# A change to a kernel

A Trainium2 kernel in Tile. Each change is traced through the code before it is run; then its result is given, and at the end why.

## The reference

~~~python
import numpy as np
import jax
import jax.numpy as jnp
def _softmax(x, axis=-1):
    return jax.nn.softmax(x, axis=axis)
def _gelu(x):
    return jax.nn.gelu(x, approximate=True)
def _silu(x):
    return jax.nn.silu(x)
def _sigmoid(x):
    return jax.nn.sigmoid(x)
def _layernorm(x, axis=-1, eps=1e-05):
    m = jnp.mean(x, axis=axis, keepdims=True)
    v = jnp.var(x, axis=axis, keepdims=True)
    return (x - m) / jnp.sqrt(v + eps)
def _scatter_add(tgt, idx, src, axis=0):
    return tgt.at[idx].add(src)
def _segment_sum(src, seg, n):
    return jax.ops.segment_sum(src, seg, n)
kernel_name = 'mk_adaln_d1_jaxref_r4_ba4b26'
def setup_inputs(seed: int=0):
    np.random.seed(seed)
    _w = jnp.asarray
    def _L0_attn_setup():
        import jax, jax.numpy as jnp
        import numpy as np
        NUM_HEADS = 16
        key = jax.random.key(seed)
        k1, k2, k3, k4 = jax.random.split(key, 4)
        B, N, D = (4, 512, 256)
        inputs = jax.random.normal(k1, (B, N, D), dtype=jnp.float32)
        w_in = jax.random.normal(k2, (3 * D, D), dtype=jnp.float32) * D ** (-0.5)
        w_out = jax.random.normal(k3, (D, D), dtype=jnp.float32) * D ** (-0.5)
        b_out = jax.random.normal(k4, (D,), dtype=jnp.float32) * 0.02
        return {'inputs': inputs, 'w_in': w_in, 'w_out': w_out, 'b_out': b_out}
    _L0_attn_in = _L0_attn_setup()
    def _L0_ffn_setup():
        import jax, jax.numpy as jnp
        import numpy as np
        DIM = 256
        def _reference_tuple_inner(x, W_r, W_k, W_v, mu_r, mu_k):
            B, T, C = x.shape
            x_prev = jnp.concatenate([jnp.zeros((B, 1, C), x.dtype), x[:, :-1, :]], axis=1)
            xr = mu_r * x + (1.0 - mu_r) * x_prev
            xk = mu_k * x + (1.0 - mu_k) * x_prev
            r = jax.nn.sigmoid(jnp.einsum('btc,dc->btd', xr, W_r))
            k = jnp.einsum('btc,dc->btd', xk, W_k)
            k_act = jnp.square(jax.nn.relu(k))
            out = r * jnp.einsum('btc,dc->btd', k_act, W_v)
            new_state = x[:, -1, :]
            return (out, new_state)
        key = jax.random.key(seed)
        ks = jax.random.split(key, 6)
        B, T, C = (8, 512, DIM)
        x = jax.random.normal(ks[0], (B, T, C), dtype=jnp.float32)
        s = 1.0 / np.sqrt(C)
        W_r = jax.random.uniform(ks[1], (C, C), jnp.float32, -s, s)
        W_k = jax.random.uniform(ks[2], (C, C), jnp.float32, -s, s)
        W_v = jax.random.uniform(ks[3], (C, C), jnp.float32, -s, s)
        mu_r = jax.random.uniform(ks[4], (C,), jnp.float32)
        mu_k = jax.random.uniform(ks[5], (C,), jnp.float32)
        return {'x': x, 'W_r': W_r, 'W_k': W_k, 'W_v': W_v, 'mu_r': mu_r, 'mu_k': mu_k}
    _L0_ffn_in = _L0_ffn_setup()
    _L0_c = _w((lambda *s: np.random.randn(*s).astype(np.float32) * 0.05)(8, 256))
    _L0_wmod = _w((lambda *s: np.random.randn(*s).astype(np.float32) * 0.05)(256, 6 * 256) * 256 ** (-0.5))
    _d = {'L0_attn_inputs': _L0_attn_in['inputs'], 'L0_attn_w_in': _L0_attn_in['w_in'], 'L0_attn_w_out': _L0_attn_in['w_out'], 'L0_attn_b_out': _L0_attn_in['b_out'], 'L0_ffn_W_r': _L0_ffn_in['W_r'], 'L0_ffn_W_k': _L0_ffn_in['W_k'], 'L0_ffn_W_v': _L0_ffn_in['W_v'], 'L0_ffn_mu_r': _L0_ffn_in['mu_r'], 'L0_ffn_mu_k': _L0_ffn_in['mu_k'], 'L0_c': _L0_c, 'L0_wmod': _L0_wmod}
    _x0 = _d['L0_attn_inputs']
    _d['L0_attn_inputs'] = jax.random.normal(jax.random.fold_in(jax.random.key(seed), 1), (8, 1024, 256), dtype=_x0.dtype)
    del _x0
    return _d
def reference(L0_attn_inputs, L0_attn_w_in, L0_attn_w_out, L0_attn_b_out, L0_ffn_W_r, L0_ffn_W_k, L0_ffn_W_v, L0_ffn_mu_r, L0_ffn_mu_k, L0_c, L0_wmod):
    def _L0_attn_ref(inputs, w_in, w_out, b_out):
        import jax, jax.numpy as jnp
        import numpy as np
        NUM_HEADS = 16
        B, N, D = inputs.shape
        H = NUM_HEADS
        Hd = D // H
        qkv = jnp.einsum('bnd,ed->bne', inputs, w_in)
        q, k, v = jnp.split(qkv, 3, axis=-1)
        q = q.reshape(B, N, H, Hd).transpose(0, 2, 1, 3)
        k = k.reshape(B, N, H, Hd).transpose(0, 2, 1, 3)
        v = v.reshape(B, N, H, Hd).transpose(0, 2, 1, 3)
        scores = jnp.einsum('bhqd,bhkd->bhqk', q, k) * Hd ** (-0.5)
        causal = jnp.triu(jnp.ones((N, N), dtype=bool), k=1)
        scores = jnp.where(causal, -jnp.inf, scores)
        attn = jax.nn.softmax(scores, axis=-1)
        out = jnp.einsum('bhqk,bhkd->bhqd', attn, v)
        out = out.transpose(0, 2, 1, 3).reshape(B, N, D)
        return jnp.einsum('bnd,ed->bne', out, w_out) + b_out
    def _L0_ffn_ref(x, W_r, W_k, W_v, mu_r, mu_k):
        import jax, jax.numpy as jnp
        import numpy as np
        DIM = 256
        def _reference_tuple_inner(x, W_r, W_k, W_v, mu_r, mu_k):
            B, T, C = x.shape
            x_prev = jnp.concatenate([jnp.zeros((B, 1, C), x.dtype), x[:, :-1, :]], axis=1)
            xr = mu_r * x + (1.0 - mu_r) * x_prev
            xk = mu_k * x + (1.0 - mu_k) * x_prev
            r = jax.nn.sigmoid(jnp.einsum('btc,dc->btd', xr, W_r))
            k = jnp.einsum('btc,dc->btd', xk, W_k)
            k_act = jnp.square(jax.nn.relu(k))
            out = r * jnp.einsum('btc,dc->btd', k_act, W_v)
            new_state = x[:, -1, :]
            return (out, new_state)
        return _reference_tuple_inner(x, W_r, W_k, W_v, mu_r, mu_k)[0]
    x = L0_attn_inputs
    mod = (_silu(L0_c) @ L0_wmod).reshape(L0_c.shape[0], 6, 1, -1)
    sa, ca, ga, sb, cb, gb = (mod[:, 0], mod[:, 1], mod[:, 2], mod[:, 3], mod[:, 4], mod[:, 5])
    ga = (2 * (ga >= 0) - 1) * jnp.maximum(jnp.abs(ga), 0.25)
    gb = (2 * (gb >= 0) - 1) * jnp.maximum(jnp.abs(gb), 0.25)
    h = _layernorm(x, axis=-1) * (1 + ca) + sa
    x = x + ga * _L0_attn_ref(h, L0_attn_w_in, L0_attn_w_out, L0_attn_b_out)
    h = _layernorm(x, axis=-1) * (1 + cb) + sb
    x = x + gb * _L0_ffn_ref(h, L0_ffn_W_r, L0_ffn_W_k, L0_ffn_W_v, L0_ffn_mu_r, L0_ffn_mu_k)
    return x
_drawn_inputs = setup_inputs
def setup_inputs(seed=0):
    import zlib
    import numpy as np
    out = dict(_drawn_inputs(seed))
    spreads = {}
    factors = {'L0_attn_b_out': 25.454,
     'L0_ffn_W_r': 8.0,
     'L0_ffn_W_k': 3.02,
     'L0_ffn_W_v': 2.769,
     'L0_ffn_mu_r': 8.0,
     'L0_ffn_mu_k': 5.006}
    for name, (base, spread) in spreads.items():
        noise = np.random.default_rng([zlib.crc32(name.encode()), seed]).standard_normal(out[name].shape)
        drawn = base * np.exp(spread * noise) if base else spread * noise
        out[name] = jnp.asarray(drawn.astype(out[name].dtype))
    for name, factor in factors.items():
        out[name] = (out[name] * factor).astype(out[name].dtype)
    return out
~~~

## The kernel

This version passes the check below. Parts that the changes do not touch are left out, as marked.

~~~python
from contextlib import ExitStack
import concourse.bass as bass
import concourse.tile as tile
from concourse import mybir
from concourse.masks import make_identity
from concourse._compat import with_exitstack
F32 = mybir.dt.float32
AF = mybir.ActivationFunctionType
ALU = mybir.AluOpType
AX = mybir.AxisListType
PSUM = bass.MemoryType.PSUM
P = 128
B, N, D = 8, 1024, 256
H, HD = 16, 16
DC = D // P
CW = 512
NC = N // CW
NT = CW // P
HG = 4
NG = H // HG
ST = 32
SP = 8
EPS = 1e-5
SCALE = HD**-0.5
MASKED = -1e30
VW = H * (HD + 1) + ST - HD - 1
KEPT = 4
STEPS = {
    "a": [(0, 0, True)],
    "b": [(0, 3, True), (0, 1, True)],
    "c": [(0, 2, True), (1, 2, True)],
    "d": [(1, 3, True), (1, 1, True)],
    "e": [(1, 0, True)],
    **{i: [(1, i, False)] for i in range(NT)},
    "f": [(0, 1, True)],
    "g": [(0, 2, True), (0, 3, True)],
    "h": [(1, 1, True)],
    "i": [(1, 2, True), (1, 3, True)],
}
WHOLE = tuple(range(NT))
ORDER = ("a", "b", "c", "d", "e", *WHOLE)
ORDER_S = ("a", 0, "b", "e", "c", "d", 1, 2, 3)
FIRST, LAST = ("a", "f", "g"), ("e", "h", "i")
LAG = 9
PIECES = {0: NT, 1: 2 * NT}
GROUPS = {
    "c": (0, ("a", "b", "c"), True),
    "e": (1, ("c", "d", "e"), False),
    1: (1, (0, 1), False),
    3: (1, (2, 3), True),
}
GROUPS_APART = {
    "g": (0, FIRST, True),
    1: (1, (0, 1), False),
    3: (1, (2, 3), False),
    "i": (1, LAST, True),
}
@with_exitstack
def adaln_block(
    ctx: ExitStack,
    tc: tile.TileContext,
    x: bass.AP,
    wqk: bass.AP,
    wv: bass.AP,
    wo: bass.AP,
    b_out: bass.AP,
    w_r: bass.AP,
    w_k: bass.AP,
    w_v: bass.AP,
    mu_r: bass.AP,
    mu_k: bass.AP,
    cT: bass.AP,
    wmod: bass.AP,
    out: bass.AP,
):
    nc = tc.nc
    const = ctx.enter_context(tc.tile_pool(name="const", bufs=1))
    sb = ctx.enter_context(tc.tile_pool(name="sb", bufs=1))
    dram = ctx.enter_context(tc.tile_pool(name="dram", bufs=1, space=bass.MemoryType.DRAM))
    ps_t = ctx.enter_context(tc.tile_pool(name="ps_t", bufs=4, space=PSUM))
    ps_s = ctx.enter_context(tc.tile_pool(name="ps_s", bufs=2, space=PSUM))
    def bank(name):
        return ps_t.tile([P, CW], F32, tag="t", name=name)
    late = [False]
    def bank_apart(name):
        if late[0]:
            return ps_s.tile([P, 2, CW], F32, tag="s", name=name)[:, 0, :]
        return bank(name)
    issued = {}
    strict = [False]
    start = [False]
    class InOrder:
        def __init__(self, engine, always=False):
            self.engine, self.always = engine, always
        def __getattr__(self, name):
            f = getattr(self.engine, name)
            def g(*args, **kwargs):
                made = f(*args, **kwargs)
                if self.always or strict[0] or start[0]:
                    before = issued.get(id(self))
                    if before:
                        tc.add_manual_dep(
                            made.ins,
                            before.name,
                            mybir.DependencyInfo(
                                mybir.DependencyClass.NoSync, mybir.DependencyReason.DATA
                            ),
                            reason="in order",
                        )
                    issued[id(self)] = made.ins
                return made
            return g
    pe, dve, act = InOrder(nc.tensor, True), InOrder(nc.vector), InOrder(nc.scalar)
    pool, sync = InOrder(nc.gpsimd), InOrder(nc.sync)
    clock = [-1]
    due = []
    def later(f, steps=1, urgent=False):
        if strict[0]:
            due.append((clock[0] + steps, not urgent, f))
        else:
            f()
    def transfers():
        some = sorted((d for d in due if d[0] <= clock[0]), key=lambda d: d[1])
        due[:] = [d for d in due if d[0] > clock[0]]
        for _, _, f in some:
            f()
    A = {(b, c): {} for b in range(B) for c in range(NC)}
    G = [dict() for _ in range(B)]
    U = [dict() for _ in range(B * NG)]
    def tokens(ap, b, c):
        return ap[b, c * CW : (c + 1) * CW, :].rearrange("(t p) d -> p t d", p=P)
    def load_xa(b, c):
        place = dict(tag="xb", bufs=3) if (b, c) == (0, 1) else dict(tag="xa")
        A[b, c]["xa"] = sb.tile([P, NT, D], F32, name=f"xa{b}_{c}", **place)
        sync.dma_start(A[b, c]["xa"], tokens(x, b, c))
    load_xa(0, 0)
    def load(ap, cols, name):
        t = const.tile([P, DC, cols], F32, tag=name, name=name)
        sync.dma_start(t, ap.rearrange("(c p) e -> p c e", p=P))
        return t
    scT = load(cT, B, "scT")
    wm = []
    for n, k in enumerate((0, 1, 3, 4)):
        wm.append(sb.tile([P, DC, D], F32, tag="w", bufs=8, name=f"wm{n}"))
# ... lines 145 to 149 left out
    for c in range(DC):
        padded.append(
            sb.tile([P, 2 * H, ST], F32, tag="mix", bufs=2, name=f"padded{c}")
        )
    of_padded = wqk.rearrange("(c p) (h e) -> c p h e", p=P, e=ST)
    def load_padded(heads):
        for n in range(2):
            of = slice(n * H + heads.start, n * H + heads.stop)
            for c in range(DC):
                sync.dma_start(padded[c][:, of, :], of_padded[c, :, of, :])
# ... lines 160 to 166 left out
    wqk_sb = const.tile([P, DC, 2 * D], F32, tag="wqk_sb", name="wqk_sb")
    wv_sb = load(wv, D, "wv_sb")
    wgate = const.tile([P, DC, 2, D], F32, tag="wgate", name="wgate")
# ... lines 170 to 178 left out
    mus = const.tile([P, 2, DC], F32, tag="mus", name="mus")
    for n, mu in enumerate((mu_r, mu_k)):
        sync.dma_start(mus[:, n, :], mu.rearrange("(c p) -> p c", p=P))
    b_bc = const.tile([P, D], F32, tag="b_bc", name="b_bc")
    sync.dma_start(b_bc, b_out.partition_broadcast(P))
    ident = const.tile([P, P], F32, tag="ident", name="ident")
    make_identity(nc, ident)
    m_half = const.tile([P, NT], F32, tag="m_half", name="m_half")
    pool.memset(m_half, -0.5)
    q_of, k_of = [], []
    for u in range(KEPT):
        q_of.append(const.tile([P, N], F32, tag=f"q{u}", name=f"q{u}"))
        k_of.append(const.tile([P, N], F32, tag=f"k{u}", name=f"k{u}"))
    zero = const.tile([P, 1], F32, tag="zero", name="zero")
    one = const.tile([P, 1], F32, tag="one", name="one")
    pool.memset(zero, 0.0)
    pool.memset(one, 1.0)
    def clear_strips(u):
        act.copy(q_of[u], zero.to_broadcast([P, N]))
        act.copy(k_of[u], one.to_broadcast([P, N]))
    v_of = []
    for n in range(2 * NC):
        v_of.append(const.tile([P, NT, VW], F32, tag=f"v{n}", name=f"v{n}"))
    padded_of = [
        [
            [
                dram.tile([NC, 2 * HG, ST, CW], F32, tag=f"pad{m}{n}{half}", name=f"pad{m}{n}{half}")
# ... lines 206 to 211 left out
    def clear_dram(m, half):
        for n, of in enumerate((q_of[3], k_of[3])):
            for c in range(NC):
                sync.dma_start(padded_of[m][n][half][c, :, HD:, :], of[:, :CW])
    def clear_v(n):
        to = v_of[n].rearrange("p t e -> p (t e)")
        act.copy(to, one.to_broadcast([P, NT * VW]))
    def strips(t):
        return t.rearrange("(j s) n -> j s n", s=ST)
    def row_of(t):
        return strips(t)[:, HD, :]
    def v_tile(b, i):
        return v_of[(b * NC + i // NT) % (2 * NC)][:, i % NT]
    modT = const.tile([P, 4, DC, B], F32, tag="modT", name="modT")
    sg = const.tile([P, DC, B], F32, tag="sg", name="sg")
    def modulation(n0):
        pm = bank(f"pm{n0}")
        for n in (n0, n0 + 1):
            for f in range(DC):
                at = ((n - n0) * DC + f) * B
                for c in range(DC):
                    pe.matmul(
                        pm[:, at : at + B],
                        wm[n][:, c, f * P : (f + 1) * P],
                        scT[:, c, :],
                        start=(c == 0),
                        stop=(c == DC - 1),
                    )
        dve.tensor_copy(
            modT[:, n0 : n0 + 2].rearrange("p k f b -> p (k f b)"), pm[:, : 2 * DC * B]
        )
        dve.tensor_scalar_add(modT[:, n0 + 1], modT[:, n0 + 1], 1.0)
    SHIFT_A, SCALE_A, SHIFT_B, SCALE_B = range(4)
    gates_of = dram.tile([B, 2 * D], F32, tag="gates", name="gates")
    def gates():
# ... lines 247 to 255 left out
        both = sb.tile([B, 2, 2 * D], F32, tag="h", bufs=2, name="gates")
# ... lines 257 to 265 left out
    def rows_of_gates(b):
        G[b]["gates"] = sb.tile([P, 2 * D], F32, tag="gates", name=f"gates{b}")
        sync.dma_start(G[b]["gates"], gates_of[b, :].partition_broadcast(P))
    def fold(b, n):
        gate = G[b]["gates"]
        name, of = (("wo", wo_sb), ("wv", wfv_sb))[n]
        G[b][name] = sb.tile([P, DC, D], F32, tag=f"{name}b", bufs=2, name=f"{name}b{b}")
        for c in range(DC):
            pool.tensor_mul(G[b][name][:, c, :], of[:, c, :], gate[:, n * D : (n + 1) * D])
        if n == 0:
            G[b]["bias"] = sb.tile([P, D], F32, tag="biasb", bufs=2, name=f"biasb{b}")
            pool.tensor_mul(G[b]["bias"], b_bc, gate[:, :D])
    def statistics(xt, S, tag, half):
        if half == 0:
            S["st"] = sb.tile([P, NT, 6], F32, tag="st", bufs=2, name=f"st{tag}")
            S["mv"] = sb.tile([P, NT, 2], F32, tag="mv", bufs=2, name=f"mv{tag}")
            S["rs"] = sb.tile([P, NT], F32, tag="rs", bufs=2, name=f"rs{tag}")
            S["away"] = sb.tile([P, NT], F32, tag="away", bufs=2, name=f"away{tag}")
# ... lines 284 to 293 left out
    def normalise(xt, S, tag, half):
        if half == 0:
            S["h"] = sb.tile([P, NT, D], F32, tag="h", bufs=2, name=f"h{tag}")
# ... lines 297 to 315 left out
    def transposed(h, to, b, d, shift, scale, name):
        pt = bank(name)
        for t in range(NT):
            pe.transpose(
                pt[:, t * P : (t + 1) * P], h[:, t, d * P : (d + 1) * P], ident
            )
        by, at = modT[:, scale, d, b : b + 1], modT[:, shift, d, b : b + 1]
        if d and (shift == SHIFT_A or late[0]):
            dve.tensor_scalar(to, pt, by, at, ALU.mult, ALU.add)
        else:
            act.activation(to, pt, AF.Identity, bias=at, scale=by)
    def rows(to, lhs, rhs, ts):
        for n, t in enumerate(ts):
            for d in range(DC):
                pe.matmul(
                    to[:, n * D : (n + 1) * D],
                    lhs[:, d, t * P : (t + 1) * P],
                    rhs[:, d, :],
                    start=(d == 0),
                    stop=(d == DC - 1),
                )
    def prep(b, c):
        S = A[b, c]
        def stats(half):
            statistics(S["xa"], S, f"a{b}_{c}", half)
        def norm(half):
            normalise(S["xa"], S, f"a{b}_{c}", half)
            if half == 0:
                return
            nxt = b * NC + c + 1
            if 1 < nxt < B * NC:
                later(lambda: load_xa(nxt // NC, nxt % NC))
        def turn():
            S["hT"] = sb.tile([P, DC, CW], F32, tag="hT", bufs=2, name=f"hT{b}_{c}")
            for d in range(DC):
                name = f"pta{b}_{c}_{d}"
                transposed(S["h"], S["hT"][:, d, :], b, d, SHIFT_A, SCALE_A, name)
        def qk(n, half):
            pq = bank(f"pq{b}_{c}_{n}_{half}")
            at = n * D + half * P
            for d in range(DC):
                pe.matmul(
                    pq,
                    wqk_sb[:, d, at : at + P],
                    S["hT"][:, d, :],
                    start=(d == 0),
                    stop=(d == DC - 1),
                )
            w = sb.tile([P, CW], F32, tag="qk", bufs=3, name=f"qk{b}_{c}_{n}_{half}")
            if n == 0:
                act.mul(w, pq, SCALE)
            else:
                act.copy(w, pq)
            later(lambda: sync.dma_start(padded_of[b % 2][n][half][c, :, :HD, :], w))
        def v(t0):
            pv = bank(f"pv{b}_{c}_{t0}")
            rows(pv, S["hT"], wv_sb, (t0, t0 + 1))
            to = v_of[(b * NC + c) % (2 * NC)]
            act.copy(
                to[:, t0 : t0 + 2, : H * (HD + 1)].rearrange(
                    "p t (h e) -> p t h e", e=HD + 1
                )[:, :, :, :HD],
                pv.rearrange("p (t h e) -> p t h e", t=2, e=HD),
            )
        return dict(
            stats0=lambda: stats(0),
            stats1=lambda: stats(1),
            norm0=lambda: norm(0),
            norm1=lambda: norm(1),
            turn=turn,
            q0=lambda: qk(0, 0),
            k0=lambda: qk(1, 0),
            q1=lambda: qk(0, 1),
            k1=lambda: qk(1, 1),
            v0=lambda: v(0),
            v2=lambda: v(2),
        )
    def direct(c, n, g):
        pq = bank(f"pd{c}_{n}_{g}")
        for d in range(DC):
            pe.matmul(
                pq,
                padded[d][:, n * H + g * HG : n * H + (g + 1) * HG, :].rearrange("p h e -> p (h e)"),
                A[0, c]["hT"][:, d, :],
                start=(d == 0),
                stop=(d == DC - 1),
            )
        to = (q_of, k_of)[n][g][:, c * CW : (c + 1) * CW]
        if n == 0:
            act.mul(to, pq, SCALE)
        else:
            act.activation(to, pq, AF.Identity, bias=below)
    def to_chip(u):
        b, g = divmod(u, NG)
        for n, of in enumerate((q_of, k_of)):
            heads = slice(g % 2 * HG, (g % 2 + 1) * HG)
            sync.dma_start(
                of[u % KEPT].rearrange("p (c n) -> p c n", c=NC),
                padded_of[b % 2][n][g // 2][:, heads].rearrange("c h s n -> (h s) c n"),
            )
    def maxima(u, k, half):
        V = U[u]
        q, kk = q_of[u % KEPT], k_of[u % KEPT]
        js = (2 * half, 2 * half + 1)
        pp = ps_s.tile([P, 2, CW], F32, tag="s", name=f"pp{u}_{k}_{half}")
        parts, at = [], 0
        for c, i, diagonal in STEPS[k]:
            if ("max", c) not in V:
                V["max", c] = sb.tile(
                    [P, c + 1, HG * NT], F32, tag=f"max{c}", bufs=2, name=f"max{u}_{c}"
                )
            t = NT - 1 - i if diagonal else i
            n = (t + 1) * P if diagonal else CW
            parts.append((c, t, slice(at, at + n), diagonal))
            at += n
        def products(m):
            if m >= len(parts):
                return
            c, t, cols, diagonal = parts[m]
            q0 = c * CW + t * P
            k0 = c * CW if diagonal else 0
            for n2, j in enumerate(js):
                rs = slice(j * ST, (j + 1) * ST)
                pe.matmul(
                    pp[:, n2, cols],
                    q[rs, q0 : q0 + P],
                    kk[rs, k0 : k0 + cols.stop - cols.start],
                    start=True,
                    stop=True,
                )
        def largest():
            for c, t, cols, diagonal in parts:
                n = cols.stop - cols.start
                mx = V["max", c][:, 0 if diagonal else 1]
                to = mx.rearrange("p (j t) -> p j t", t=NT)[:, js[0] : js[0] + 2, t]
                if diagonal:
                    for n2 in range(2):
                        dve.tensor_tensor_reduce(
# ... lines 454 to 458 left out
                            op0=ALU.add,
                            op1=ALU.max,
                            accum_out=to[:, n2 : n2 + 1],
                        )
                else:
                    dve.tensor_reduce(to, pp[:, :, cols], AX.X, ALU.max)
        return products, largest
    def join(u, c):
        V = U[u]
        if c:
            mx = V["max", c]
            dve.tensor_max(mx[:, 0], mx[:, 0], mx[:, 1])
    def subtract(u, c):
        V = U[u]
        mx = V["max", c]
        pt = bank(f"pmx{u}_{c}")
        pe.transpose(pt[: HG * NT, :P], mx[:, 0], ident)
        row = sb.tile([HG * NT, P], F32, tag="mrow", name=f"mrow{u}_{c}")
        act.mul(row, pt[: HG * NT, :P], -1.0)
        to = row_of(q_of[u % KEPT])[:, c * CW : (c + 1) * CW]
        later(
            lambda: sync.dma_start(
                to.rearrange("j (t n) -> j t n", t=NT),
                row,
            ),
            urgent=True,
        )
    def parts_of(k):
        parts, at = [], 0
        for c, i, diagonal in STEPS[k]:
            lo = i * P if diagonal else 0
            parts.append((c, c * NT + i if diagonal else i, lo, slice(at, at + CW - lo)))
            at += CW - lo
        return parts, at
    def weights(u, k, half):
        diagonal = STEPS[k][0][2]
        V = U[u]
        q, kk = q_of[u % KEPT], k_of[u % KEPT]
        js = (2 * half, 2 * half + 1)
        pw = [ps_t.tile([P, CW], F32, tag="t", name=f"pw{u}_{k}_{j}") for j in js]
        parts, total = parts_of(k)
        def products(m):
            if m >= len(parts):
                return
            c, kt, lo, cols = parts[m]
            for n2, j in enumerate(js):
                rs = slice(j * ST, (j + 1) * ST)
                pe.matmul(
                    pw[n2][:, cols],
                    kk[rs, kt * P : (kt + 1) * P],
                    q[rs, c * CW + lo : (c + 1) * CW],
                    start=True,
                    stop=True,
                )
        def exponentials():
            w = sb.tile([P, 2, CW], F32, tag="w", bufs=8, name=f"w{u}_{k}_{half}")
            for n2 in range(2):
                act.activation(w[:, n2, :total], pw[n2][:, :total], AF.Exp)
            if diagonal:
                blocks = len(parts)
                apart = parts[-1][3].start or CW
                on = w.rearrange("p h (m q) -> p h m q", q=apart)[:, :, :blocks, :P]
                pool.affine_select(
                    out=on,
                    in_=on,
                    pattern=[[0, 2], [0, blocks], [1, P]],
                    compare_op=ALU.is_ge,
                    fill=0.0,
                    base=0,
                    channel_multiplier=-1,
                )
            V["w", k, half] = w
        return products, exponentials
    def groups_of(u):
        return GROUPS_APART if u >= B * NG - 2 else GROUPS
    def attend(u, k, then):
        c, steps, _ = groups_of(u)[k]
        V = U[u]
        b, g = divmod(u, NG)
        po = bank(f"po{u}_{k}")
        parts = sorted(
            ((at, *part[1:]) for at in steps for part in parts_of(at)[0] if part[0] == c),
            key=lambda part: part[2],
        )
        ws = {(at, half): V["w", at, half] for at in steps for half in range(2)}
        for m, (at, kt, lo, cols) in enumerate(parts):
            for j in range(HG):
                pe.matmul(
                    po[j * ST : (j + 1) * ST, lo:],
                    v_tile(b, kt)[:, (g * HG + j) * (HD + 1) :][:, :ST],
                    ws[at, j // 2][:, j % 2, cols],
                    start=m == 0,
                    stop=m == len(parts) - 1,
                )
        then()
        if ("o", c) not in V:
            V["o", c] = sb.tile([P, CW], F32, tag="o", bufs=3, name=f"o{u}_{c}")
            act.copy(V["o", c], po)
        elif strict[0]:
            more = sb.tile([P, CW], F32, tag="more", bufs=2, name=f"more{u}_{k}")
            act.copy(more, po)
            pool.tensor_add(V["o", c], V["o", c], more)
        else:
            dve.tensor_add(V["o", c], V["o", c], po)
    def gather(u, c):
        V = U[u]
        b, g = divmod(u, NG)
        S = A[b, c]
        if g == 0:
            S["oT"] = sb.tile([P, DC, CW], F32, tag=f"oT{c}", bufs=2, name=f"oT{b}_{c}")
        if g % 2 == 0:
            S["od"] = dram.tile([2 * HG, ST, CW], F32, tag="od", bufs=4, name=f"od{u}_{c}")
        od = S["od"][(g % 2) * HG : (g % 2 + 1) * HG]
        sync.dma_start(od.rearrange("h s n -> (h s) n"), V["o", c])
        at = (g % 2) * HG * HD
        later(
            lambda: sync.dma_start(S["oT"][at : at + HG * HD, g // 2, :], od[:, :HD, :])
        )
    def turn_sums(u, c):
        o = U[u]["o", c]
        pt = bank(f"psum{u}_{c}")
        for t in range(NT):
            pe.transpose(pt[:, t * P : (t + 1) * P], o[:, t * P : (t + 1) * P], ident)
        inv = sb.tile([P, NT, HG], F32, tag="few", bufs=2, name=f"inv{u}_{c}")
        dve.reciprocal(inv, pt.rearrange("p (t j s) -> p t j s", t=NT, s=ST)[:, :, :, HD])
        wide = sb.tile([P, NT, HG, ST], F32, tag="over", bufs=2, name=f"wide{u}_{c}")
        dve.tensor_copy(wide, inv.unsqueeze(3).to_broadcast([P, NT, HG, ST]))
        U[u]["wide", c] = wide
    def gather_last(u, c):
        o, wide = U[u]["o", c], U[u]["wide", c]
        b, g = divmod(u, NG)
        po = bank(f"pinv{u}_{c}")
        for t in range(NT):
            pe.matmul(
                po[:, t * P : (t + 1) * P],
                wide[:, t].rearrange("p j s -> p (j s)"),
                ident,
                start=True,
                stop=True,
            )
        dve.tensor_mul(o, o, po)
        def side_by_side():
            for j in range(HG):
                at = (g % 2) * HG * HD + j * HD
                queue = act if j % 2 and c and u == B * NG - 1 else sync
                queue.dma_start(
                    A[b, c]["oT"][at : at + HD, g // 2, :], o[j * ST : j * ST + HD, :]
                )
        if c:
# ... lines 608 to 610 left out
    def spread_sums(b, c, d):
        S = A[b, c]
        S["few", d] = sb.tile([2 * HG * SP, CW // SP], F32, tag="few", bufs=2, name=f"few{b}_{c}_{d}")
        sync.dma_start(S["few", d], S["od"][:, HD, :].rearrange("h (s q) -> h s q", s=SP))
    def invert(b, c, d):
        few = A[b, c]["few", d]
        dve.reciprocal(few, few)
    def write_over(b, c, d):
        S = A[b, c]
        over = dram.tile([2 * HG, CW], F32, tag="over", bufs=4, name=f"over{b}_{c}_{d}")
        sync.dma_start(over.rearrange("h (s q) -> (h s) q", s=SP), S["few", d])
        S["overs", d] = over
    def read_over(b, c, d):
        S = A[b, c]
        S["over", d] = sb.tile([P, CW], F32, tag="over", bufs=2, name=f"ov{b}_{c}_{d}")
        sync.dma_start(
            S["over", d],
            S["overs", d].unsqueeze(1).to_broadcast([2 * HG, HD, CW]),
        )
    def divide(b, c, d):
        S = A[b, c]
        pool.tensor_mul(S["oT"][:, d, :], S["oT"][:, d, :], S["over", d])
    def post(b, c):
        S = A[b, c]
        before = {}
        def load_xb():
            S["x"] = sb.tile([P, NT, D], F32, tag="xb", bufs=3, name=f"xb{b}_{c}")
            sync.dma_start(S["x"], tokens(x, b, c))
        def bias():
            for t in range(NT):
                pool.tensor_add(S["x"][:, t, :], S["x"][:, t, :], G[b]["bias"])
        def flat(t0):
            return S["x"][:, t0 : t0 + 2, :].rearrange("p t e -> p (t e)")
        def project(t0):
            py = bank_apart(f"py{b}_{c}_{t0}")
            rows(py, S["oT"], G[b]["wo"], (t0, t0 + 1))
            dve.tensor_add(flat(t0), flat(t0), py)
        def stats(half):
            statistics(S["x"], S, f"b{b}_{c}", half)
        def norm(half):
            normalise(S["x"], S, f"b{b}_{c}", half)
        def turn():
            S["h2T"] = sb.tile([P, DC, CW + 1], F32, tag="h2T", name=f"h2T{b}_{c}")
            if c == 0:
                pool.memset(S["h2T"][:, :, 0:1], 0.0)
            else:
                pool.tensor_copy(S["h2T"][:, :, 0:1], A[b, 0]["edge"])
            for d in range(DC):
                to = S["h2T"][:, d, 1:]
                transposed(S["h"], to, b, d, SHIFT_B, SCALE_B, f"ptb{b}_{c}_{d}")
        def mix():
            if c == 0:
                S["edge"] = sb.tile([P, DC, 1], F32, tag="edge", name=f"edge{b}")
                pool.tensor_copy(S["edge"], S["h2T"][:, :, CW:])
            S["step"] = sb.tile([P, DC, CW], F32, tag="step", name=f"step{b}_{c}")
            S["mix"] = sb.tile([P, DC, CW], F32, tag="mix", bufs=2, name=f"mix{b}_{c}")
            for d in range(DC):
                pool.tensor_sub(
                    S["step"][:, d, :], S["h2T"][:, d, 1:], S["h2T"][:, d, :CW]
                )
        def mixed(n, d):
            dve.scalar_tensor_tensor(
                (S["mix"], S["step"])[n][:, d, :],
                S["step"][:, d, :],
                mus[:, n, d : d + 1],
                S["h2T"][:, d, :CW],
                ALU.mult,
                ALU.add,
            )
        def receptance(t0):
            pr = bank_apart(f"pr{b}_{c}_{t0}")
            rows(pr, S["mix"], wr_sb, (t0, t0 + 1))
            name = f"r{b}_{c}_{t0}"
            if (b, c) == (B - 1, NC - 1):
                r = sb.tile([P, 2, CW], F32, tag="w", bufs=8, name=name)[:, 0, :]
            else:
                r = sb.tile([P, CW], F32, tag="r", bufs=2, name=name)
            act.activation(r, pr, AF.Tanh, scale=0.5)
            S["r", t0] = r
        def key(e):
# ... lines 691 to 699 left out
            if e == 0:
                S["ka"] = sb.tile([P, DC, CW], F32, tag="mix", bufs=2, name=f"ka{b}_{c}")
# ... lines 702 to 704 left out
        def multiplied(t0):
            S["pv", t0] = pv = bank_apart(f"pkv{b}_{c}_{t0}")
            rows(pv, S["ka"], G[b]["wv"], (t0, t0 + 1))
        def valued(t0):
            r, pv = S["r", t0], S["pv", t0]
            dve.scalar_tensor_tensor(r, r, 1.0, pv, ALU.add, ALU.mult)
            pool.tensor_add(flat(t0), flat(t0), r)
            if t0:
                later(lambda: sync.dma_start(tokens(out, b, c), S["x"]))
        def tail(other):
            def columns(half):
                return slice(half * CW // 2, (half + 1) * CW // 2)
            st = sb.tile([P, NT, 6], F32, tag="st", bufs=2, name="st_last")
            mv = sb.tile([P, NT, 2], F32, tag="mv", bufs=2, name="mv_last")
            rs = sb.tile([P, NT], F32, tag="rs", bufs=2, name="rs_last")
            away = sb.tile([P, 2], F32, tag="away", bufs=2, name="away_last")
            h = sb.tile([P, NT, D], F32, tag="h", bufs=2, name="h_last")
            h2T = sb.tile([P, DC, CW + 1], F32, tag="h2T", name="h2T_last")
            step = sb.tile([P, DC, CW], F32, tag="step", name="step_last")
            S["mix"] = sb.tile([P, DC, CW], F32, tag="mix", bufs=2, name="mix_last")
# ... lines 725 to 773 left out
                def one(n, d):
                    dve.scalar_tensor_tensor(
                        (S["mix"], step)[n][:, d, of],
                        step[:, d, of],
                        mus[:, n, d : d + 1],
                        h2T[:, d, of],
                        ALU.mult,
                        ALU.add,
                    )
# ... lines 783 to 805 left out
            def values(half):
                t0 = 2 * half
                r = S["r", t0]
                for ts in ((t0,), (t0 + 1,)) if half else ((t0, t0 + 1),):
# ... lines 810 to 818 left out
                    )
            start[0] = True
            project(0)
            normal(0)
# ... lines 823 to 827 left out
            turned(1)
            late[0] = False
            mixed_half(0)
            mixed_half(1)
            S["ka"] = sb.tile([P, DC, CW], F32, tag="mix", bufs=2, name="ka_last")
# ... lines 833 to 838 left out
            values(1)
        return dict(
            load=load_xb,
            bias=bias,
            project0=lambda: project(0),
            project2=lambda: project(2),
            stats0=lambda: stats(0),
            stats1=lambda: stats(1),
            norm0=lambda: norm(0),
            norm1=lambda: norm(1),
            turn=turn,
            mix=mix,
            mixed00=lambda: mixed(0, 0),
            mixed01=lambda: mixed(0, 1),
            mixed10=lambda: mixed(1, 0),
            mixed11=lambda: mixed(1, 1),
            receptance0=lambda: receptance(0),
            receptance2=lambda: receptance(2),
            key0=lambda: key(0),
            key1=lambda: key(1),
            multiplied0=lambda: multiplied(0),
            multiplied2=lambda: multiplied(2),
            valued0=lambda: valued(0),
            valued2=lambda: valued(2),
            value0=lambda: (multiplied(0), valued(0)),
            value2=lambda: (multiplied(2), valued(2)),
            tail=tail,
        )
    soon = []
    turns = []
    def heat():
        pt = bank_apart(f"heat{clock[0]}")
        for n in range(5):
            pe.transpose(pt[:, :P], ident, ident)
    def step(T, T1, S, now, fill):
        alone = not (T and S)
        if not S and not late[0]:
            late[0] = True
        clock[0] = now
        transfers()
        parts = []
        for half in range(2):
            if T:
                parts.append((half, weights(*T, half)))
            if S:
                parts.append((half, maxima(*S, half if alone else 1 - half)))
        for half in range(1 if alone else 2):
            some = [p for at, p in parts if alone or at == half]
            for m in range(2):
                for products, _ in some:
                    products(m)
            for _, after in some:
                after()
        while soon and soon[0][0] <= now:
            soon.pop(0)[1]()
        for f in fill:
            f()
        if not S and not fill:
            heat()
        def turned_maxima():
            while turns and turns[0][0] <= now:
                turns.pop(0)[1]()
        if T1 and T1[1] in groups_of(T1[0]):
            finish(T1, now, turned_maxima)
        turned_maxima()
        if S:
            u = S[0]
            for c, _, _ in STEPS[S[1]]:
                left[u, c] = left.get((u, c), PIECES[c]) - 1
                if left[u, c] == 0:
                    join(u, c)
                    turns.append((now + 1, lambda c=c: subtract(u, c)))
        soon.sort(key=lambda z: z[0])
    def finish(T, now, then=lambda: None):
        u, k = T
        attend(u, k, then)
        c, _, ends = groups_of(u)[k]
        if ends:
            b, g = divmod(u, NG)
            if u >= B * NG - 2:
                soon.append((now + 1, lambda: turn_sums(u, c)))
                soon.append((now + 2, lambda: gather_last(u, c)))
                return
            soon.append((now + 1, lambda: gather(u, c)))
            if g % 2:
                for n, f in enumerate((spread_sums, invert, write_over, read_over)):
                    soon.append((now + 2 + n, lambda f=f: f(b, c, g // 2)))
                soon.append((now + 7, lambda: divide(b, c, g // 2)))
    left = {}
    n_fill = NG * len(ORDER)
    y, z = B * NG - 2, B * NG - 1
    units = [(u, k) for u in range(y) for k in ORDER]
    units_s = [(u, k) for u in range(y) for k in (ORDER_S if u else ORDER)]
    order_s = [
        *units_s,
        *[(y, k) for k in (*FIRST, *WHOLE)],
        *[(z, k) for k in FIRST],
        *[(y, k) for k in LAST],
        *[(z, k) for k in (*LAST, *WHOLE)],
    ]
    order_t = [
        *units,
        *[(y, k) for k in FIRST],
        *[(z, k) for k in FIRST],
        *[(y, k) for k in (*WHOLE, *LAST)],
        *[(z, k) for k in (*WHOLE, *LAST)],
    ]
    slots, early = ([[] for _ in range(len(order_t) + LAG)] for _ in range(2))
    POST = """
    -12 x.load; -6 x.bias; 6 x.project0; 7 x.stats0; 7 y.load; 8 x.project2; 9 x.stats1; 9 x.norm0;
    10 x.norm1; 10 y.bias; 11 x.turn; 12 x.mix; 13 x.mixed00; 13 x.mixed01; 15 y.project0;
    15 x.mixed10; 16 y.stats0; 17 y.norm0; 17 y.project2; 17 x.mixed11; 18 y.stats1;
    19 x.receptance0; 19 y.norm1; 20 y.turn; 20 x.receptance2; 20 x.key0; 21 y.mix; 22 x.key1;
    22 y.mixed00; 24 x.value0; 24 y.mixed01; 25 y.mixed10; 26 y.mixed11; 26 x.value2;
    28 y.receptance0; 29 y.receptance2; 29 y.key0; 31 y.key1; 33 y.value0; 35 y.value2
    """
    POST_LAST = """
    -12 x.load; -6 x.bias; 2 x.project0; 5 x.project2; 6 x.stats0; 7 y.load; 7 x.stats1; 8 y.bias;
    8 x.norm0; 9 x.norm1; 9 y.project0; 10 x.turn; 11 x.mix; 11 y.project2; 12 x.mixed00;
    12 y.stats0; 13 x.mixed01; 13 x.mixed10; 14 x.mixed11; 14 x.receptance0; 15 x.receptance2;
    15 y.stats1; 16 y.norm0; 17 x.key0; 17 y.norm1; 18 x.key1; 18 y.turn; 19 y.mix; 20 x.value0;
    20 y.mixed00; 21 y.mixed01; 21 y.mixed10; 22 x.value2; 22 y.mixed11; 22 y.receptance0;
    23 y.receptance2; 26 y.key0; 30 y.key1; 31 y.value0; 33 y.value2
    """
    PREP = """
    -9 m.stats0; -8 m.stats1; -6 m.norm0; -4 m.norm1; -3 m.turn; -2 n.stats0; 0 n.stats1; 1 m.q0;
    2 n.norm0; 2 m.k0; 2 m.v0; 4 n.norm1; 4 m.v2; 4 m.q1; 6 n.turn; 10 m.k1; 11 n.q0; 11 n.k0;
    13 n.q1; 13 n.k1; 22 n.v0; 31 n.v2
    """
    GATES = "16 rows; 26 fold0; 34 fold1"
    START = """
    0 n.turn; 3 m.q1; 4 m.k1; 5 n.q1; 6 n.k1; 7 m.v0; 8 m.v2; 11 n.v0; 13 n.v2
    """
    PREP_FIRST = """
    6 m.stats0; 7 m.stats1; 8 m.norm0; 9 m.norm1; 10 m.turn; 11 m.q0; 11 n.stats0; 11 m.k0;
    12 n.stats1; 13 n.norm0; 14 n.norm1; 15 n.turn; 16 n.q0; 17 n.k0; 19 m.v0; 20 m.v2; 20 m.q1;
    22 m.k1; 22 n.q1; 25 n.k1; 29 n.v0; 31 n.v2
    """
    END = """
    16 x.load; 18 x.bias; 26 y.load; 28 x.project0; 28 y.bias; 29 x.stats0; 29 x.project2;
    30 x.stats1; 30 x.norm0; 31 x.norm1; 31 x.turn; 32 x.mix; 32 x.mixed00; 33 x.mixed01;
    33 x.mixed10; 33 x.mixed11; 34 heat; 35 x.receptance0
    """
    def place(table, at, **of):
        for item in table.split(";"):
            n, name = item.split()
            whose, _, what = name.rpartition(".")
            f = of[whose][what] if whose else of[what]
            (early if what.startswith("norm") else slots)[at + int(n)].append(f)
    first, second = prep(0, 0), prep(0, 1)
    place(START, 0, m=first, n=second)
    for n, of in (
        (0, (0, 0, 1)),
        (1, (1, 0, 0)),
        (1, (1, 1, 0)),
        (2, (0, 1, 1)),
        (2, (1, 0, 1)),
        (3, (1, 1, 1)),
    ):
        slots[n].append(lambda of=of: direct(*of))
    slots[2].append(lambda: compact())
    for n, m, half in ((1, 0, 1), (4, 1, 0), (6, 1, 1), (8, 0, 0)):
        slots[n].append(lambda m=m, half=half: clear_dram(m, half))
    slots[17].append(gates)
    slots[9].append(lambda: modulation(2))
    slots[6].append(lambda: clear_v(2))
    slots[7].append(lambda: clear_v(3))
    for u in range(2, B * NG):
        n = max((u - 3) * len(ORDER) + LAG + 1, LAG + u)
        if u >= NG and u % NG == 0:
            n += len(ORDER)
        slots[n].append(lambda u=u: to_chip(u))
    ready = {}
    for b in range(B):
        at = LAG + b * n_fill
        ready[b] = post(b, 0), post(b, 1)
        if b:
            place(POST if b < B - 1 else POST_LAST, at, x=ready[b - 1][0], y=ready[b - 1][1])
        if b < B - 1:
            place(PREP if b else PREP_FIRST, at, m=prep(b + 1, 0), n=prep(b + 1, 1))
        place(
            GATES,
            at if b < B - 1 else at - LAG,
            rows=lambda b=b: rows_of_gates(b),
            fold0=lambda b=b: fold(b, 0),
            fold1=lambda b=b: fold(b, 1),
        )
    place(END, at, x=ready[b][0], y=ready[b][1], heat=heat)
    mask = const.tile([P, CW], F32, tag="mask", name="mask")
    pool.memset(mask, 0.0)
    pool.affine_select(
        out=mask,
        in_=mask,
        pattern=[[-1, CW]],
        compare_op=ALU.is_ge,
        fill=MASKED,
        base=CW - P,
        channel_multiplier=1,
    )
    below = const.tile([P, 1], F32, tag="below", name="below")
    def warm(count, name):
        pt = bank(name)
        for n in range(count):
            pe.matmul(pt[:, :P], ident, ident, start=True, stop=True)
    def compact():
        for c in range(DC):
            act.copy(
                wqk_sb[:, c, :].rearrange("p (h e) -> p h e", e=HD), padded[c][:, :, :HD]
            )
    start[0] = True
    dve.tensor_reduce(
        below, ident.rearrange("p (j m s) -> p j m s", m=2, s=HD)[:, :, 1, :], AX.XY, ALU.add
    )
    clear_strips(3)
    warm(18, "warm0")
    act.activation(sg, scT, AF.Tanh, scale=0.5)
    dve.tensor_scalar(sg, sg, 1.0, 0.5, ALU.add, ALU.mult)
    dve.tensor_mul(scT, scT, sg)
    for n in range(2):
        clear_v(n)
    first["stats0"](), first["stats1"]()
    first["norm0"](), first["norm1"]()
    modulation(0)
    first["turn"]()
    direct(0, 0, 0), direct(0, 1, 0)
    for f in ("stats0", "stats1", "norm0", "norm1"):
        second[f]()
    start[0] = False
    strict[0] = True
    for now, f in enumerate(e + f for e, f in zip(early, slots)):
        step(
            order_t[now - LAG] if now >= LAG else None,
            order_t[now - LAG - 1] if now > LAG else None,
            order_s[now] if now < len(order_s) else None,
            now,
            f,
        )
    strict[0] = False
    finish(order_t[-1], len(slots))
    for n, f in ((1, "receptance2"), (2, "key0"), (2, "key1")):
        soon.append((len(slots) + n, ready[B - 1][0][f]))
    soon.sort(key=lambda z: z[0])
    strict[0] = True
    while soon or due:
        clock[0] += 1
        transfers()
        while soon and soon[0][0] <= clock[0]:
            soon.pop(0)[1]()
    strict[0] = False
    ready[B - 1][1]["tail"](ready[B - 1][0])
def kernel(
    L0_attn_inputs,
# ... lines 1091 to 1100 left out
):
# ... lines 1102 to 1120 left out
    }
    nc = bacc.Bacc("TRN2", target_bir_lowering=False, num_devices=1)
    arrays, args = {}, []
    for name, a in given.items():
        a = np.ascontiguousarray(a)
        arrays[f"in_{name}"] = a
        args.append(
            nc.dram_tensor(
# ... lines 1129 to 1131 left out
    args.append(nc.dram_tensor("out_0", (B, N, D), F32, kind="ExternalOutput").ap())
    with tile.TileContext(nc) as tc:
        adaln_block(tc, *args)
    r = run_bass_kernel_spmd(nc, [arrays], core_ids=[0])
    return r.results[0]["out_0"]
~~~

## The check

Each version is built for the chip and then run in the instruction-level simulator with its race detector on. The run must end, and the outputs must be finite and agree with the reference within bounds. A version can fail by a data race, a semaphore race, a deadlock, NaN or inf, wrong values, a read of memory that it has not written, or a refusal by the build. The simulator fills memory that was never written with NaN and refuses most reads of bytes that still belong to an earlier tile. Tile gives a tile its slot at its first write; tiles of one tag take their slots in the order in which the code first writes them, while other ready work may be reordered; a deadlock over slots is found when the kernel is built.

## Change 1, to the kernel above

~~~diff
--- before.py
+++ after.py
@@ -55,6 +55,7 @@
     3: (1, (2, 3), False),
     "i": (1, LAST, True),
 }
+GROUPS_LAST = {**GROUPS_APART, "i": (1, LAST, False), 3: (1, (2, 3), True)}
 @with_exitstack
 def adaln_block(
     ctx: ExitStack,
@@ -530,7 +531,7 @@
             V["w", k, half] = w
         return products, exponentials
     def groups_of(u):
-        return GROUPS_APART if u >= B * NG - 2 else GROUPS
+        return {y: GROUPS_APART, z: GROUPS_LAST}.get(u, GROUPS)
     def attend(u, k, then):
         c, steps, _ = groups_of(u)[k]
         V = U[u]
@@ -941,7 +942,7 @@
         *[(y, k) for k in FIRST],
         *[(z, k) for k in FIRST],
         *[(y, k) for k in (*WHOLE, *LAST)],
-        *[(z, k) for k in (*WHOLE, *LAST)],
+        *[(z, k) for k in (*LAST, *WHOLE)],
     ]
     slots, early = ([[] for _ in range(len(order_t) + LAG)] for _ in range(2))
     POST = """
@@ -952,13 +953,17 @@
     22 y.mixed00; 24 x.value0; 24 y.mixed01; 25 y.mixed10; 26 y.mixed11; 26 x.value2;
     28 y.receptance0; 29 y.receptance2; 29 y.key0; 31 y.key1; 33 y.value0; 35 y.value2
     """
+    POST_INTO_LAST = POST.replace(
+        "29 y.key0; 31 y.key1; 33 y.value0; 35 y.value2",
+        "31 y.key0; 37 y.key1; 40 y.value0; 42 y.value2",
+    )
     POST_LAST = """
     -12 x.load; -6 x.bias; 2 x.project0; 5 x.project2; 6 x.stats0; 7 y.load; 7 x.stats1; 8 y.bias;
     8 x.norm0; 9 x.norm1; 9 y.project0; 10 x.turn; 11 x.mix; 11 y.project2; 12 x.mixed00;
     12 y.stats0; 13 x.mixed01; 13 x.mixed10; 14 x.mixed11; 14 x.receptance0; 15 x.receptance2;
     15 y.stats1; 16 y.norm0; 17 x.key0; 17 y.norm1; 18 x.key1; 18 y.turn; 19 y.mix; 20 x.value0;
-    20 y.mixed00; 21 y.mixed01; 21 y.mixed10; 22 x.value2; 22 y.mixed11; 22 y.receptance0;
-    23 y.receptance2; 26 y.key0; 30 y.key1; 31 y.value0; 33 y.value2
+    21 y.mixed00; 21 y.mixed01; 22 x.value2; 22 y.mixed10; 23 y.mixed11; 24 y.receptance0;
+    25 y.receptance2; 26 y.key0; 30 y.key1; 31 y.value0; 33 y.value2
     """
     PREP = """
     -9 m.stats0; -8 m.stats1; -6 m.norm0; -4 m.norm1; -3 m.turn; -2 n.stats0; 0 n.stats1; 1 m.q0;
@@ -967,12 +972,12 @@
     """
     GATES = "16 rows; 26 fold0; 34 fold1"
     START = """
-    0 n.turn; 3 m.q1; 4 m.k1; 5 n.q1; 6 n.k1; 7 m.v0; 8 m.v2; 11 n.v0; 13 n.v2
+    0 n.turn; 3 m.q1; 4 m.k1; 5 n.q1; 6 heat; 7 n.k1; 8 heat; 10 m.v0; 11 m.v2; 13 n.v0; 13 n.v2
     """
     PREP_FIRST = """
-    6 m.stats0; 7 m.stats1; 8 m.norm0; 9 m.norm1; 10 m.turn; 11 m.q0; 11 n.stats0; 11 m.k0;
-    12 n.stats1; 13 n.norm0; 14 n.norm1; 15 n.turn; 16 n.q0; 17 n.k0; 19 m.v0; 20 m.v2; 20 m.q1;
-    22 m.k1; 22 n.q1; 25 n.k1; 29 n.v0; 31 n.v2
+    5 m.stats0; 6 m.stats1; 7 m.norm0; 8 m.norm1; 9 m.turn; 10 m.q0; 11 m.k0; 11 n.stats0;
+    12 n.stats1; 13 n.norm0; 14 n.norm1; 15 n.turn; 16 n.q0; 17 n.k0; 19 m.v0; 20 m.q1; 22 m.k1;
+    24 n.q1; 26 n.k1; 28 m.v2; 29 n.v0; 31 n.v2
     """
     END = """
     16 x.load; 18 x.bias; 26 y.load; 28 x.project0; 28 y.bias; 29 x.stats0; 29 x.project2;
@@ -986,7 +991,7 @@
             f = of[whose][what] if whose else of[what]
             (early if what.startswith("norm") else slots)[at + int(n)].append(f)
     first, second = prep(0, 0), prep(0, 1)
-    place(START, 0, m=first, n=second)
+    place(START, 0, m=first, n=second, heat=heat)
     for n, of in (
         (0, (0, 0, 1)),
         (1, (1, 0, 0)),
@@ -997,14 +1002,14 @@
     ):
         slots[n].append(lambda of=of: direct(*of))
     slots[2].append(lambda: compact())
-    for n, m, half in ((1, 0, 1), (4, 1, 0), (6, 1, 1), (8, 0, 0)):
+    for n, m, half in ((1, 0, 1), (3, 1, 0), (5, 1, 1), (7, 0, 0)):
         slots[n].append(lambda m=m, half=half: clear_dram(m, half))
     slots[17].append(gates)
-    slots[9].append(lambda: modulation(2))
+    slots[10].append(lambda: modulation(2))
     slots[6].append(lambda: clear_v(2))
     slots[7].append(lambda: clear_v(3))
     for u in range(2, B * NG):
-        n = max((u - 3) * len(ORDER) + LAG + 1, LAG + u)
+        n = max((u - 3) * len(ORDER) + LAG + 1, LAG + u + 1)
         if u >= NG and u % NG == 0:
             n += len(ORDER)
         slots[n].append(lambda u=u: to_chip(u))
@@ -1013,7 +1018,7 @@
         at = LAG + b * n_fill
         ready[b] = post(b, 0), post(b, 1)
         if b:
-            place(POST if b < B - 1 else POST_LAST, at, x=ready[b - 1][0], y=ready[b - 1][1])
+            place({B - 1: POST_LAST, B - 2: POST_INTO_LAST}.get(b, POST), at, x=ready[b - 1][0], y=ready[b - 1][1])
         if b < B - 1:
             place(PREP if b else PREP_FIRST, at, m=prep(b + 1, 0), n=prep(b + 1, 1))
         place(
~~~

### Trace

1. Hunks in order.
 - New `GROUPS_LAST`: for the last unit, "i" no longer ends the group and 3 does.
 - `groups_of` picks by `y`, `z`.
 - `order_t`: `z` takes LAST before WHOLE. This touches tags "w", "o", "more" and PSUM tag "t".
 - `POST_INTO_LAST`, used at b = 6: `y.key0`, `key1`, `value0`, `value2` move later. This touches "mix", "step", "r", "xb", "wvb".
 - `POST_LAST`: y.mixed and y.receptance move later.
 - `START`: two heats added, n.k1 and the v steps later; `place` gets `heat=heat`.
 - `PREP_FIRST`: stats, norm and turn one slot earlier, m.v2, m.q1, n.q1, n.k1 moved.
 - `clear_dram` slots 3, 5, 7; `modulation(2)` at 10; the `to_chip` floor is raised by one.

2. Names. `y, z = B * NG - 2, B * NG - 1` gives 30 and 31 in the same function and is assigned before any `step`. The `z` in `soon.sort(key=lambda z: z[0])` is the lambda's own. The replace string stands on one line of `POST`, so it matches. For "6 heat", rpartition gives an empty owner and `of["heat"]` exists.

3. Is the last unit's query row ready for LAST? Units 0 to 29 fill indices 0..269. In `order_s`, z LAST is 283..285 and z WHOLE is 286..289. The eighth piece of c = 1 falls at now 289, `subtract` at 290, and its DMA is emitted by `transfers` at 291. In `order_t`, z LAST is 283..285, so its weights run at now 292..294. Emission precedes every read, and Tile orders the data.

4. Does each attend find its weights and cover its bank? For z, T1 is "i" at 295 with e, h, i stored. Sorting by `lo` puts e first with lo = 0, so `start=m == 0` covers all 512 columns of each strip, and later parts only narrow. Step 1 is attended at 297 with (0, 1), both lo = 0. Then `finish(order_t[-1], len(slots))` takes (z, 3) with (2, 3), which now ends. All eight key tiles are summed once. "i" creates "o" by copy, group 1 adds through `more`, and the last, with strict off, adds by `dve.tensor_add`. `turn_sums` is queued at 300 and `gather_last` at 301, after that add. Parts of `gather_last` and `tail` are left out; their visible inputs keep the same names.

5. Could tag "w" with 8 slots deadlock? Two tiles are made per step. z LAST holds 6, and step z0 adds 2 before attend "i" at 295: 8, which fits. After that, 4 plus 2. Before it, y LAST 6 plus z "e" 2 is 8 at 292, and that attend follows in the same step.

6. Tag "w" at the start: wm0..3 take four slots, and `modulation(0)` ends wm0 and wm1 before the loop. Step 9 makes 2 tiles and step 10 makes 2 before its fill, so 2 + 4 = 6 are live when `modulation(2)` runs. Step 11 needs 6 tiles, step 12 needs 8, and wm2 and wm3 are finished by then. It fits exactly. modT's second half is first read by x.turn at 45 + 11 = 56.

7. Are the v tiles written before use? Unit 0's "c" attend is at now 12 and reads v_of[0]; m.v0 is at 10 and m.v2 at 11. "e" is attended at 14 and reads v_of[1]; n.v0 and n.v2 are at 13. For batch 1, m.v0 is at 28, m.v2 at 37, n.v0 at 38, n.v2 at 40; the first attend is index 38, now 48. The ones in v_of[0..3] come from `clear_v` before the loop and at slots 6 and 7.

8. `to_chip` versus the padded writes. u = 2 goes at max(1, 12) = 12 and u = 3 at 13. n.k1 at 7 sends its DMA at 8, and `clear_dram(0, 1)` is at 1. Unit 2's maxima start at 18. u = 4 and u = 5 go at 28; n.k0 is at 9 + 17 = 26, DMA 27. u = 6 goes at 37; the new n.k1 is at 9 + 26 = 35, DMA 36. The margin is one step but the emission order is right. `clear_dram` reads q_of[3] and k_of[3]; `direct` writes only g = 0 and 1, and `to_chip(3)` at 13 follows slot 7.

9. Rotations in `PREP_FIRST`. hT: m.turn at 18 needs the first hT, last read by m.v2 at 11; n.turn at 24 needs the second, last read at 13. The next turn, for batch 2, is at 45 - 3 = 42; m.v2 is at 37. The one after is at 51, with n.v2 at 40. Tag "h": norm0 at 16, `gates` at 17, m.turn reads at 18, n.norm0 at 22; the two slots suffice. `load_xa(1, 1)` is emitted at 18, after norm1 at 17 and before n.stats0 at 20. m.stats0 at 14 reads an xa loaded before the loop.

10. `POST_INTO_LAST`, at = 225: key0 256, key1 262, value0 265, value2 267, output DMA 268. Is anything reclaimed earlier? "r": next at 275. "step": next x.mix at 272. "mix": y's ka is first written at 256, after x.value2 at 251; the next mix tile is written at 273. "wvb": fold of batch 7 at 286, after wv5's last use at 267. "xb": the load at 268 takes the slot whose output left at 252, and the load at 277 takes the one left at 268. All close. The body of `key` is partly left out; its input step stays live.

11. `POST_LAST`: mixed00 and 01 at 21, mixed10 at 22, mixed11 at 23, receptance at 24 and 25, key0 at 26. mixed(0, d) still reads `step` before mixed(1, d) overwrites it. "r" was released by x.value2 at 22, and y's ka at 26 follows x's ka, done at 22. END's (7, 0) mix at 32 needs y.mix, last read at 25.

12. Added heats at 6 and 8: `late[0]` is false, so each takes a "t" bank and transposes fp32 `ident` into fp32 PSUM on TensorE, which is legal. Names heat6 and heat8 are unique. No reader exists, and the bank frees after the PE writes; the neighbours on PE stay in emission order. The Trainium skill says TensorE matmuls start and complete in program order, so the five overwrites cannot cross.

13. Weighing: no fault follows from any step. The riskiest new access is attend of z "i" at now 295 with all eight "w" slots in use. It closes because `for f in fill` makes no "w" tile there and attend's reads release six slots before z1's weights. Next is `to_chip(6)` at 37 after the DMA at 36, ordered by `transfers()`. The forecast is that the version passes.

Verdict before the run: it passes the check (chance of passing: 90 in 100).

### Result

The version passed the check. It also gave the right result on a Trainium2 chip.

## Why change 1 passed

A near version produced NaN or inf:

~~~text
NonfiniteError: dt.float32@pw4_d_0_2241_set:[[512, 128], [1, 512]]_acted has 79 nonfinite elements, 0.12054443359375%
~~~

From that version to this one:

~~~diff
--- before.py
+++ after.py
@@ -1003,5 +1003,5 @@
         slots[n].append(lambda of=of: direct(*of))
     slots[2].append(lambda: compact())
-    for n, m, half in ((1, 0, 1), (13, 1, 0), (16, 1, 1), (20, 0, 0)):
+    for n, m, half in ((1, 0, 1), (3, 1, 0), (5, 1, 1), (7, 0, 0)):
         slots[n].append(lambda m=m, half=half: clear_dram(m, half))
     slots[17].append(gates)
@@ -1010,5 +1010,5 @@
     slots[7].append(lambda: clear_v(3))
     for u in range(2, B * NG):
-        n = max((u - 3) * len(ORDER) + LAG + 1, LAG + u)
+        n = max((u - 3) * len(ORDER) + LAG + 1, LAG + u + 1)
         if u >= NG and u % NG == 0:
             n += len(ORDER)
~~~

`clear_dram` takes its padding from `q_of[3]` and `k_of[3]`, which hold zeros and ones only until `to_chip(3)` loads unit 3 there. The code's rule: every clear must be written before that load. Here the clears stand at slots 1, 3, 5 and 7, and `to_chip(3)` at max(10, 13) = 13. The starting kernel had 1, 4, 6, 8 against 12. `direct` writes only g = 0 and 1, so nothing else touches the source in between.

The near version cleared `(13, 1, 0)`, `(16, 1, 1)` and `(20, 0, 0)` with `to_chip(3)` at 12. Each late clear copied unit 3's queries and keys into rows `HD:`. Unit 4 is batch 1, g = 0, and reads `padded_of[1][n][0]`, the buffer filled at 13. Its padding products were then no longer zero, and its key row HD, which multiplies the subtracted maximum, no longer held one. The message names `pw4_d_0`, `_acted`, with 79 of 65,536 elements nonfinite: likely overflow in `AF.Exp`. Every byte was written and the accesses ordered, so only the values were wrong. The raised floor alone would put `to_chip(3)` in slot 13 after the clear there, leaving 16 and 20 late (not run).

The trace in hindsight. The forecast was right. Step 8 decided it: "`to_chip(3)` at 13 follows slot 7", with the source tiles named, though not what a late clear would copy, and step 13 ranked the "w" slots above it. Step 1 misreads three tables. "m.q1 ... moved" is false: it stays at 20; m.q0 moved from 11 to 10. "stats, norm and turn one slot earlier" holds for m only; n's keep 11 to 15. "the v steps later" is false for n.v2, which stays at 13. In `POST_LAST`, "y.mixed ... move later" is false for y.mixed01, which stays at 21. Later steps use the right slots. Step 4 rests partly on left-out `tail` and `gather_last`, step 10 on `key`; the pass settles those for the simulator, and the correct chip result stands separately.

To carry over. When a clear or fill is rescheduled and its source is a tile borrowed from later work, compare its slot with the first load that overwrites that source, as well as with the readers of its destination.
